# A change to a kernel

A Trainium2 kernel in raw Bass. Each change is traced through the code before it is run; then its result is given, and at the end why.

## The inputs

The reference program's inputs, by name, type and shape:

~~~text
x: float32 [384, 1024]
src: int32 [6528]
dst: int32 [6528]
edge_type_5: int32 [6528]
L0_gnn_edge_type_weights: float32 [4]
L0_gnn_wq: float32 [1024, 1024]
L0_gnn_bq: float32 [1024]
L0_gnn_wk: float32 [1024, 1024]
L0_gnn_bk: float32 [1024]
L0_gnn_wv: float32 [1024, 1024]
L0_gnn_bv: float32 [1024]
L0_gnn_wiq: float32 [1024, 1024]
L0_gnn_biq: float32 [1024]
L0_gnn_wik: float32 [1024, 1024]
L0_gnn_bik: float32 [1024]
L0_gnn_wiv: float32 [1024, 1024]
L0_gnn_biv: float32 [1024]
L0_gnn_wo: float32 [1024, 1024]
L0_gnn_bo: float32 [1024]
~~~

## The kernel

This version passes the check below. Parts that the changes do not touch are left out, as marked.

~~~python
from contextlib import ExitStack
import numpy as np
import concourse.bass as bass
from concourse import mybir
F32 = mybir.dt.float32
F32R = mybir.dt.float32r
F16 = mybir.dt.float16
BF16 = mybir.dt.bfloat16
I32 = mybir.dt.int32
ALU = mybir.AluOpType
ACT = mybir.ActivationFunctionType
P = 128
N = 384
F = 1024
H = 16
D = F // H
NT = N // P
KT = F // P
PAIRS = H // 2
E = 6528
ET = E // P
EG = 4
GROUPS = -(-ET // EG)
DST_ROW = 64
NW = 3 + 3 + 1
SLABS = NW * KT
HALF = 512
GS = F // HALF
KS = KT // GS
RAW = 3
RING = 4
AHEAD = RING - 1
EPS = 1e-5
LOW = -3.0e38
SCALE = 1.0 / float(np.sqrt(D))
UNWRITTEN = -1.0
assert SCALE == 0.125 and H * D == F and ET * P == E
V0, VV0, Q0, K0, QK0, O0 = 0, KT, 2 * KT, 3 * KT, 4 * KT, 6 * KT
BQ, BK, BV, BIQ, BIK, BIV = (n * KT for n in range(6))
WARM = [18, 4, 3]
TILES_AHEAD = 3
UNITS_FROM = 2
CHAIN = (NT + ET) // 2
LATE = CHAIN - NT
UNIT_ORDER = [6, 0, 7, 1, 8, 2, 9, 3, 10, 4, 11, 5, 12]
assert 2 * CHAIN == NT + ET and LATE == 6 * EG and sorted(UNIT_ORDER) == list(range(GROUPS))
LO_ALL = QK0 + TILES_AHEAD + 3
def tiles_of(group):
    return range(group * EG, min((group + 1) * EG, ET))
def gat_kernel(nc, slabs, x, edge_cols, edge_rows, edge_weights, biases, bo, out):
    with ExitStack() as ctx:
        def sb(name, shape, dt):
            return ctx.enter_context(nc.sbuf_tensor(name, shape, dt))
        def sem(name):
            return ctx.enter_context(nc.semaphore(name))
        x_sb = sb("x_sb", [P, NT, F], F32)
        a_hi = sb("a_hi", [P, KT, N], F32R)
        a_lo = sb("a_lo", [P, KT, N], F32R)
# ... lines 59 to 63 left out
        raw = sb("raw", [P, RAW, F], F32)
        w_hi = sb("w_hi", [P, RING, F], F32R)
# ... lines 66 to 70 left out
        work = sb("work", [P, NT * N + N], F32)
        prob = sb("prob", [P, 3, NT, N], F32)
        pt_hi = sb("pt_hi", [P, NT, N], F32R)
        pt_lo = sb("pt_lo", [P, NT, N], F32R)
        work2 = sb("work2", [P, NT * N + N], F32)
        bias = sb("bias", [P, 6 * KT], F32)
        cols_i = sb("cols_i", [P, 3, ET], I32)
        cols = sb("cols", [P, 2, ET], F32)
        rows_i = sb("rows_i", [ET, 2, P], I32)
        rows = sb("rows", [ET, 2, P], F32)
        key_row = sb("key_row", [ET, P], F32)
        key = sb("key", [P, ET], F32)
        later = sb("later", [P, ET], F32)
        junk = sb("junk", [P, 2, P], BF16)
        key_dump = sb("key_dump", [P, ET], F32)
        live = sb("live", [P, ET], F32)
        cell = sb("cell", [P, ET], I32)
        dump = sb("dump", [P, ET], F32)
        self_cell = sb("self_cell", [P, NT], I32)
# ... lines 90 to 95 left out
        ident = sb("ident", [P, P], F32)
# ... lines 97 to 99 left out
        mean_var = sb("mean_var", [P, NT, 2], F32)
        var_eps = sb("var_eps", [P, NT], F32)
        minus_half = sb("minus_half", [P, NT], F32)
        rstd = sb("rstd", [P, NT], F32)
        shift = sb("shift", [P, NT], F32)
# ... lines 105 to 116 left out
        cells = [nc.dram_tensor(f"cells{c}", (N * N + P, 1), F32) for c in range(2)]
        key_rows = nc.dram_tensor("key_rows", (1, E), F32)
        def key_copy(pos):
            first, n = [(work2, 0), (work2, 4), (work2, 8), (work, 0), (work, 4), (work, 8), (prob, 19), (prob, 23),
                        (prob, 3), (prob, 7), (prob, 11), (prob, 15), (prob, 0)][pos], len(tiles_of(UNIT_ORDER[pos])) * P
            flat = prob[:, :, :, :].rearrange("p a t n -> p (a t n)") if first[0] is prob else first[0]
            return flat[:, first[1] * P:first[1] * P + n]
        def cell_rows(c):
            return cells[c][0:N * N, :].rearrange("(t p n) a -> p t (n a)", p=P, n=N)
        bank = [ctx.enter_context(nc.psum_tensor(f"bank{i}", [P, HALF], F32)) for i in range(8)]
        h_bank = [bank[5], bank[4], bank[7], bank[6], bank[0], bank[1], bank[2], bank[5]]
        tile_bank = bank[3:5]
        v2_bank = [bank[5:8], bank[0:3]]
        pair_bank = bank[3]
        head_bank = bank[4]
        cut = HALF + HALF // 2
        out_pieces = [(0, n, slice(0, HALF), bank[b][:, :]) for n, b in enumerate((3, 2, 5))]
        out_pieces += [(1, n, slice(HALF, F), bank[b][:, :]) for n, b in enumerate((6, 0))]
        out_pieces += [(1, 2, slice(HALF, cut), bank[1][:, 0:cut - HALF]), (1, 2, slice(cut, F), bank[7][:, 0:F - cut])]
        edges_in, rows_in, small_in, y_in = sem("edges_in"), sem("rows_in"), sem("small_in"), sem("y_in")
        ew_in = sem("ew_in")
        x_in = [[sem(f"x_in{t}_{b}") for b in range(2)] for t in range(NT)]
        slab_in = [sem(f"slab_in{r}") for r in range(RAW)]
        const_step, iota_ok, above_ok = sem("const_step"), sem("iota_ok"), sem("above_ok")
        dump_ok, ident_ok, fill_ok = sem("dump_ok"), sem("ident_ok"), sem("fill_ok")
        edge_step, rows_ok, key_row_ok, keys_out, later_ok, value_ok = (
            sem("edge_step"), sem("rows_ok"), sem("key_row_ok"), sem("keys_out"), sem("later_ok"), sem("value_ok"))
        keys_in = [sem(f"keys_in{i}") for i in range(GROUPS)]
        value_step, live_ok, cell_ok = sem("value_step"), sem("live_ok"), sem("cell_ok")
        filled = sem("filled")
        scattered = [sem(f"scattered{c}") for c in range(2)]
        mask_in = sem("mask_in")
        sp_step, sp_in, sp_exp, sp_ln, sp_ok = sem("sp_step"), sem("sp_in"), sem("sp_exp"), sem("sp_ln"), sem("sp_ok")
        mask_step, mask_ok = sem("mask_step"), sem("mask_ok")
        stats_step, stats_agg, var_ok, rstd_ok, shift_ok, h_ok = (
            sem("stats_step"), sem("stats_agg"), sem("var_ok"), sem("rstd_ok"), sem("shift_ok"), sem("h_ok"))
        h_step, h_last_ok = sem("h_step"), sem("h_last_ok")
        h_turned, h_hi, h_lo = sem("h_turned"), sem("h_hi"), sem("h_lo")
        half_hi, half_lo, early_hi = sem("half_hi"), sem("half_lo"), sem("early_hi")
        slab_hi, slab_lo, slab_lo_dve, slab_used = sem("slab_hi"), sem("slab_lo"), sem("slab_lo_dve"), sem("slab_used")
        tile_hi, tile_lo = sem("tile_hi"), sem("tile_lo")
        v2_done, v2_hi, v2_lo = sem("v2_done"), sem("v2_hi"), sem("v2_lo")
        score_done, masked = sem("score_done"), sem("masked")
        exp_done, inv_ok, prob_ok = sem("exp_done"), sem("inv_ok"), sem("prob_ok")
        pt_done, pt_hi_ok, pt_lo_ok = sem("pt_done"), sem("pt_hi_ok"), sem("pt_lo_ok")
        head_done, half_ok, head_sum, head_hi, head_lo = (
            sem("head_done"), sem("half_ok"), sem("head_sum"), sem("head_hi"), sem("head_lo"))
        y_ok, out_done, out_ok, stored = sem("y_ok"), sem("out_done"), sem("out_ok"), sem("stored")
        def score_bank(c):
            return bank[(0, 1, 7, 2, 5, 6)[c]]
        def pt_bank(h, m):
            return bank[((0, 1, 7), (2, 5, 6))[h % 2 if h < H - 4 else 0][m]]
        block = ctx.enter_context(nc.Block())
        def tile_place(t):
            stage, j = t // KT, t % KT
            if stage < 3:
                hi, lo, b = [(b_hi, b_lo, BV), (b_hi, b_lo, BQ), (c_hi, c_lo, BK)][stage]
                return hi[:, j, :], lo[:, j, :], b + j, tile_bank[t % 2]
            pair = (t - 3 * KT) // 2
            hi, lo, b = [(q2_hi, q2_lo, BIQ), (k2_hi, k2_lo, BIK)][t % 2]
            return hi[:, pair % 2, :], lo[:, pair % 2, :], b + pair, bank[4] if t - 3 * KT in (1, 3) else pair_bank
        def split_place(s):
            j = s - O0 - KS
            if j < 0:
                return w_hi[:, s % RING, :], w_lo[:, s % RING, :]
            hi, lo = (b_hi, b_lo) if j < 3 else (c_hi, c_lo)
            part = slice(j % 3 * F, (j % 3 + 1) * F)
            return tuple(a[:, :, :].rearrange("p k n -> p (k n)")[:, part] for a in (hi, lo))
        def wait_split_place(eng, s):
            if s >= O0 + KS:
                eng.wait_ge(slab_used, O0)
            elif s >= RING:
                eng.wait_ge(slab_used, s - RING + 1)
        def lo_by_vector(s):
            return 2 <= s < LO_ALL
        def lo_count(s):
            return sum(lo_by_vector(r) == lo_by_vector(s) for r in range(s + 1))
        def wait_lo(eng, s):
            eng.wait_ge(slab_lo_dve if lo_by_vector(s) else slab_lo, lo_count(s))
        def slabs_of_step(j):
            return [range(38 + 2 * j, 39 + 2 * j), range(39 + 2 * j, 40 + 2 * j)] if j < PAIRS - 2 else [
                range(50 + 3 * (j - 6), 51 + 3 * (j - 6)), range(51 + 3 * (j - 6), 53 + 3 * (j - 6))]
        def chunk_at(j, n, x):
            return 6 * j + 2 * n + x
        def slab_of(t):
            return t if t < KT else t + KT
        def rows_of(h):
            own = (h % 2) * D
            return slice(own, own + D), slice(D - own, 2 * D - own)
# ... lines 206 to 208 left out
        def _(sp_eng):
            for t in range(NT):
                sp_eng.dma_start(x_sb[:, t, 0:HALF], x[t * P:(t + 1) * P, 0:HALF]).then_inc(x_in[t][0], 16)
            def load_keys(pos):
                unit = UNIT_ORDER[pos]
                part = key_rows[0:1, unit * EG * P:(unit * EG + len(tiles_of(unit))) * P]
                sp_eng.dma_start(key_copy(pos), part.to_broadcast([P, len(tiles_of(unit)) * P])).then_inc(
                    keys_in[pos], 16)
            for s in range(SLABS):
# ... lines 218 to 224 left out
                if s == 1:
# ... lines 226 to 228 left out
                    for i in range(2):
                        sp_eng.dma_start(rows_i[:, i, :], edge_rows[i * DST_ROW:i * DST_ROW + ET, :]).then_inc(rows_in, 16)
                    sp_eng.dma_start(cols_i[:], edge_cols).then_inc(edges_in, 16)
                if s == 2:
# ... lines 233 to 235 left out
                if s == 3:
                    sp_eng.wait_ge(key_row_ok, 1)
                    sp_eng.dma_start(key_rows[0, :].rearrange("(t e) -> t e", e=P), key_row[:]).then_inc(keys_out, 16)
                if 4 <= s < 4 + GROUPS:
                    if s == 4:
                        sp_eng.wait_ge(keys_out, 16)
                    elif s == 10:
                        sp_eng.wait_ge(filled, 32)
                    load_keys(s - 4)
                if s == Q0 + 2:
                    sp_eng.wait_ge(h_turned, KT)
                    sp_eng.wait_ge(later_ok, 3 * EG)
                    for t in range(NT):
                        sp_eng.dma_start(y[:, t, :], x[t * P:(t + 1) * P, :]).then_inc(y_in, 16)
# ... lines 250 to 255 left out
        def _(pool):
            nc.gpsimd.iota(iota[:], pattern=[[1, N]], base=0, channel_multiplier=0,
                           allow_small_or_imprecise_dtypes=True).then_inc(iota_ok, 1)
            nc.gpsimd.memset(above[:], 1.0).then_inc(const_step, 1)
            nc.gpsimd.memset(ident[:], 0.0).then_inc(const_step, 1)
            nc.gpsimd.memset(minus_half[:], -0.5).then_inc(const_step, 1)
            nc.gpsimd.iota(dump[:], pattern=[[0, ET]], base=N * N, channel_multiplier=1,
                           allow_small_or_imprecise_dtypes=True).then_inc(dump_ok, 1)
            for t in range(NT):
                nc.gpsimd.iota(self_cell[:, t:t + 1], pattern=[[0, 1]], base=t * P * (N + 1),
                               channel_multiplier=N + 1).then_inc(dump_ok, 1)
            pool.wait_ge(const_step, 3)
            nc.gpsimd.affine_select(out=above[:], in_=above[:], compare_op=ALU.is_gt, fill=0.0,
                                    base=0, pattern=[[1, P]], channel_multiplier=-1).then_inc(above_ok, 1)
            nc.gpsimd.affine_select(out=ident[:], in_=ident[:], compare_op=ALU.not_equal, fill=1.0,
                                    base=0, pattern=[[-1, P]], channel_multiplier=1).then_inc(ident_ok, 1)
            for c in range(2):
                nc.gpsimd.memset(prob[:, c], (LOW, UNWRITTEN)[c]).then_inc(fill_ok, 1)
            for t in range(NT):
                pool.wait_ge(var_ok, t + 1)
                nc.gpsimd.tensor_tensor(rstd[:, t:t + 1], var_eps[:, t:t + 1], minus_half[:, 0:1],
                                        ALU.pow).then_inc(rstd_ok, 1)
            def split_lo(s):
                pool.wait_ge(slab_hi, s)
                hi, lo = split_place(s)
                nc.gpsimd.tensor_tensor(lo, raw[:, s % RAW, :], hi.bitcast(F32), ALU.subtract).then_inc(slab_lo, 1)
            def pair_lo_part(pair):
                pool.wait_ge(head_hi, pair + 1)
                nc.gpsimd.tensor_tensor(a_lo[:, pair, :], head_out, a_hi[:, pair, :].bitcast(F32),
                                        ALU.subtract).then_inc(head_lo, 1)
            for b in range(2):
                half = slice(b * HALF, (b + 1) * HALF)
                pool.wait_ge((half_hi, early_hi)[b], 1)
                nc.gpsimd.tensor_tensor(w_lo[:, 0, half], raw[:, 0, half], w_hi[:, 0, half].bitcast(F32),
                                        ALU.subtract).then_inc((half_lo, slab_lo)[b], 1)
            def scatter(i, c):
                if i == 0:
                    pool.wait_ge(filled, 32)
                    pool.wait_ge(sp_ok, 1)
                    pool.wait_ge(dump_ok, 1 + NT)
                else:
                    pool.wait_ge(scattered[c], 16 * i)
                if c == 0 and i < NT:
                    nc.gpsimd.indirect_dma_start(
                        out=cells[0][:, :], out_offset=bass.IndirectOffsetOnAxis(ap=self_cell[:, i:i + 1], axis=0),
                        in_=sp[:, 1, 3:4], in_offset=None).then_inc(scattered[0], 16)
                    return
                t = i - NT if c == 0 else LATE + i
                pool.wait_ge(value_ok, 1)
                pool.wait_ge(cell_ok, UNIT_ORDER.index(t // EG) + 1)
                nc.gpsimd.indirect_dma_start(
                    out=cells[c][:, :], out_offset=bass.IndirectOffsetOnAxis(ap=cell[:, t:t + 1], axis=0),
                    in_=value[:, t:t + 1], in_offset=None).then_inc(scattered[c], 16)
            split_lo(1)
            pool.wait_ge(rows_in, 32)
            nc.gpsimd.tensor_copy(rows[:], rows_i[:]).then_inc(rows_ok, 1)
            pool.wait_ge(rows_ok, 1)
            nc.gpsimd.tensor_scalar(key_row[:], rows[:, 0, :], float(N), 0.0, ALU.mult, ALU.add).then_inc(rows_ok, 1)
            pool.wait_ge(rows_ok, 2)
            nc.gpsimd.tensor_tensor(key_row[:], key_row[:], rows[:, 1, :], ALU.add).then_inc(key_row_ok, 1)
            done = 0
            while done < 2 * CHAIN:
                scatter(done // 2, done % 2)
                done += 1
            for c in range(2):
                pool.wait_ge(scattered[c], 16 * CHAIN)
                pool.dma_start((mask, mask_late)[c], cell_rows(c)).then_inc(mask_in, 16)
            def norm_part(j, n):
                for x in range(2):
                    c = 2 * n + x
                    pool.wait_ge(inv_ok, chunk_at(j, n, x) + 1)
                    nc.gpsimd.tensor_scalar(probs[j % 2][x][:, n, :], probs[j % 2][x][:, n, :],
                                            row_inv[:, j % 2, c:c + 1], 1.0, ALU.mult, ALU.mult).then_inc(prob_ok, 1)
            for j in range(PAIRS):
                first, second = slabs_of_step(j)
# ... lines 331 to 340 left out
        def _(act):
            def split_hi(s):
                act.wait_ge(slab_in[s % RAW], 16 * (s // RAW + 1))
                wait_split_place(act, s)
                nc.scalar.activation(split_place(s)[0], raw[:, s % RAW, :], ACT.Copy).then_inc(slab_hi, 1)
            def tile_hi_part(t):
                hi, _, b, psum = tile_place(t)
                act.wait_ge(slab_used, slab_of(t) + 1)
                nc.scalar.activation(hi, psum[:, 0:N], ACT.Identity, bias=bias[:, b:b + 1]).then_inc(tile_hi, 1)
            def first_slab_hi():
                half = slice(0, HALF)
                act.wait_ge(slab_in[0], 16)
                nc.scalar.activation(w_hi[:, 0, half], raw[:, 0, half], ACT.Copy).then_inc(half_hi, 1)
            for t in range(NT):
                act.dma_start(x_sb[:, t, HALF:F], x[t * P:(t + 1) * P, HALF:F]).then_inc(x_in[t][1], 16)
            for t in range(NT):
                if t == NT - 1:
                    first_slab_hi()
                if t < NT - 1:
                    act.wait_ge(shift_ok, t + 1)
                    nc.scalar.activation(x_sb[:, t, :], x_sb[:, t, :], ACT.Relu, scale=rstd[:, t:t + 1],
                                         bias=shift[:, t:t + 1]).then_inc(h_ok, 1)
                else:
                    act.wait_ge(h_step, 1)
                    act.wait_ge(rstd_ok, NT)
                    for part in (slice(0, HALF // 2), slice(HALF // 2, HALF)):
                        nc.scalar.activation(x_sb[:, t, part], x_sb[:, t, part], ACT.Copy,
                                             scale=rstd[:, t:t + 1]).then_inc(h_ok, 1)
            for k in range(KT):
                act.wait_ge(h_turned, k + 1)
                nc.scalar.activation(a_hi[:, k, :], h_bank[k][:, 0:N], ACT.Copy).then_inc(h_hi, 1)
                if k == KT // 2:
                    split_hi(1)
            for s in range(2, AHEAD):
                split_hi(s)
            act.wait_ge(sp_in, 1)
            nc.scalar.activation(sp[:, 2, :], sp[:, 1, :], ACT.Exp).then_inc(sp_exp, 1)
            act.wait_ge(small_in, 16)
            for s in range(QK0 + TILES_AHEAD):
                if s < 2:
                    tile_hi_part(s)
# ... lines 382 to 391 left out
                elif s < Q0:
                    g, k = (s - VV0) // KS, (s - VV0) % KS
                    if k == KS - 1:
                        for t in range(NT):
# ... lines 396 to 400 left out
                            nc.scalar.activation(
                                v2[:, t, g * pairs:(g + 1) * pairs, 0:4:3, :],
                                v2_bank[g][t][:, :].rearrange("p (a b d) -> p a b d", b=2, d=D),
                                ACT.Copy).then_inc(v2_hi, 1)
                else:
                    tile_hi_part(s - KT)
            def pair_hi_part(pair):
                act.wait_ge(head_sum, 2 * pair + 2)
                nc.scalar.activation(a_hi[:, pair, :], head_out, ACT.Copy).then_inc(head_hi, 1)
            def exp_part(j, n):
                for x in range(2):
                    c = 2 * n + x
                    act.wait_ge(masked, chunk_at(j, n, x) + 1)
                    nc.scalar.activation(probs[j % 2][x][:, n, :], probs[j % 2][x][:, n, :], ACT.Exp, scale=-1.0,
                                         bias=neg_max[:, j % 2, c:c + 1],
                                         accum_out=row_sum[:, j % 2, c:c + 1]).then_inc(exp_done, 1)
            def pt_hi_part(h, m):
                act.wait_ge(pt_done, h * NT + m + 1)
                nc.scalar.activation(pt_hi[:, m, :], pt_bank(h, m)[:, 0:N], ACT.Copy).then_inc(pt_hi_ok, 1)
            def half_part(h):
                own, other = rows_of(h)
                act.wait_ge(head_done, h + 1)
                b = BIV + h // 2
                nc.scalar.activation(half_sum[own, :], head_bank[other, 0:N], ACT.Identity,
                                     bias=bias[own, b:b + 1]).then_inc(half_ok, 1)
# ... lines 426 to 456 left out
        def _(dve):
            def edge_keys():
                dve.wait_ge(edges_in, 16)
                nc.vector.tensor_copy(cols[:], cols_i[:, 0:2, :]).then_inc(edge_step, 1)
                nc.vector.tensor_scalar(type3[:], cols_i[:, 2, :], 3, None, ALU.add).then_inc(edge_step, 1)
                dve.wait_ge(edge_step, 2)
                nc.vector.scalar_tensor_tensor(key[:], cols[:, 0, :], float(N), cols[:, 1, :],
                                               op0=ALU.mult, op1=ALU.add).then_inc(edge_step, 1)
                nc.vector.tensor_scalar(cls_e[:], type3[:], 3, None, ALU.bitwise_and).then_inc(edge_step, 1)
                dve.wait_ge(dump_ok, 1)
                dve.wait_ge(edge_step, 4)
                nc.vector.tensor_tensor(key_dump[:], key[:], dump[:], ALU.subtract).then_inc(edge_step, 1)
            def edge_sign():
                dve.wait_ge(ew_in, 16)
                nc.vector.tensor_scalar(sp[:, 0, :], ew[:], -1.0, None, ALU.mult).then_inc(sp_step, 1)
                nc.vector.tensor_scalar(sp[:, 4, :], ew[:], 0.0, None, ALU.max).then_inc(sp_step, 1)
                dve.wait_ge(sp_step, 1)
                nc.vector.tensor_tensor(sp[:, 1, :], sp[:, 0, :], ew[:], ALU.min).then_inc(sp_in, 1)
            def shift_part(t):
                dve.wait_ge(rstd_ok, t + 1)
                nc.vector.scalar_tensor_tensor(shift[:, t:t + 1], mean_var[:, t, 0:1], -1.0, rstd[:, t:t + 1],
                                               op0=ALU.mult, op1=ALU.mult).then_inc(shift_ok, 1)
            def edge_unit_later(pos):
                tiles = tiles_of(UNIT_ORDER[pos])
                dve.wait_ge(keys_in[pos], 16)
                dve.wait_ge(above_ok, 1)
                for i, t in enumerate(tiles):
                    turn = pos * EG + i
                    if turn >= 2:
                        dve.wait_ge(later_ok, turn - 1)
                    nc.vector.scalar_tensor_tensor(
                        junk[:, turn % 2, :], key_copy(pos)[:, i * P:(i + 1) * P], key[:, t:t + 1], above[:],
                        op0=ALU.is_equal, op1=ALU.mult, accum_out=later[:, t:t + 1]).then_inc(later_ok, 1)
            def edge_unit_cells(pos):
                tiles = tiles_of(UNIT_ORDER[pos])
                a, b = tiles[0], tiles[-1] + 1
                dve.wait_ge(later_ok, min(pos * EG + EG, ET))
                nc.vector.scalar_tensor_tensor(live[:, a:b], later[:, a:b], 0.0, key_dump[:, a:b],
                                               op0=ALU.is_equal, op1=ALU.mult).then_inc(live_ok, 1)
                dve.wait_ge(live_ok, pos + 1)
                nc.vector.tensor_tensor(cell[:, a:b], live[:, a:b], dump[:, a:b], ALU.add).then_inc(cell_ok, 1)
            def edge_unit(pos):
                edge_unit_later(pos)
                edge_unit_cells(pos)
            def edge_values():
                dve.wait_ge(sp_ln, 1)
                dve.wait_ge(sp_step, 2)
                nc.vector.tensor_tensor(sp[:, 0, :], sp[:, 3, :], sp[:, 4, :], ALU.add).then_inc(sp_step, 1)
                dve.wait_ge(sp_step, 3)
                nc.vector.tensor_scalar(sp[:, 1, :], sp[:, 0, :], 1.0 / SCALE, None, ALU.mult).then_inc(sp_ok, 1)
                dve.wait_ge(sp_ok, 1)
                nc.vector.tensor_scalar(value_part[:, 0, :], cls_e[:], 0.0, sp[:, 1, 0:1], ALU.is_equal,
                                        ALU.mult).then_inc(value_step, 1)
                for c in range(1, 4):
                    last, into = value_part[:, (c - 1) % 2, :], value if c == 3 else value_part[:, c % 2, :]
                    dve.wait_ge(value_step, 2 * c - 1)
                    nc.vector.tensor_scalar(live[:], cls_e[:], float(c), sp[:, 1, c:c + 1], ALU.is_equal,
                                            ALU.mult).then_inc(value_step, 1)
                    dve.wait_ge(value_step, 2 * c)
                    nc.vector.tensor_tensor(into[:, :], live[:], last, ALU.add).then_inc(
                        value_step if c < 3 else value_ok, 1)
                dve.wait_ge(value_ok, 1)
            for t in range(NT):
                for b in range(2):
                    dve.wait_ge(x_in[t][b], 16)
                    nc.vector.bn_stats(stats[:, t, b, :], x_sb[:, t, b * HALF:(b + 1) * HALF]).then_inc(stats_step, 1)
                    if t >= 1 and b == 0:
                        shift_part(t - 1)
                dve.wait_ge(stats_step, 2 * (t + 1))
                nc.vector.bn_aggr(mean_var[:, t, :], stats[:, t, :, :]).then_inc(stats_agg, 1)
                dve.wait_ge(stats_agg, t + 1)
                nc.vector.tensor_scalar(var_eps[:, t:t + 1], mean_var[:, t, 1:2], EPS, None, ALU.add).then_inc(var_ok, 1)
            for b in range(2):
                h_last = x_sb[:, NT - 1, b * HALF:(b + 1) * HALF]
                nc.vector.tensor_scalar(h_last, h_last, mean_var[:, NT - 1, 0:1], 0.0, ALU.subtract,
                                        ALU.max).then_inc(h_step, 1)
            dve.wait_ge(rstd_ok, NT)
            dve.wait_ge(h_step, 2)
            nc.vector.tensor_scalar(h_last, h_last, rstd[:, NT - 1:NT], None, ALU.mult).then_inc(h_last_ok, 1)
            dve.wait_ge(slab_in[0], 16)
            nc.vector.tensor_copy(w_hi[:, 0, HALF:F], raw[:, 0, HALF:F]).then_inc(early_hi, 1)
            def tile_lo_part(t):
                hi, lo, b, psum = tile_place(t)
                dve.wait_ge(tile_hi, t + 1)
                nc.vector.scalar_tensor_tensor(lo, psum[:, 0:N], bias[:, b:b + 1], hi.bitcast(F32),
                                               op0=ALU.add, op1=ALU.subtract).then_inc(tile_lo, 1)
            def pair_lo_part(pair):
                dve.wait_ge(head_hi, pair + 1)
                nc.vector.tensor_tensor(a_lo[:, pair, :], head_out, a_hi[:, pair, :].bitcast(F32),
                                        ALU.subtract).then_inc(head_lo, 1)
            def split_lo(s):
                dve.wait_ge(slab_hi, s)
                hi, lo = split_place(s)
                nc.vector.tensor_tensor(lo, raw[:, s % RAW, :], hi.bitcast(F32), ALU.subtract).then_inc(slab_lo_dve, 1)
            def build_mask():
                dve.wait_ge(mask_in, 32)
                nc.vector.scalar_tensor_tensor(mask_part, mask_late, 0.0, mask, op0=ALU.is_lt,
                                               op1=ALU.mult).then_inc(mask_step, 1)
                dve.wait_ge(mask_step, 1)
                nc.vector.scalar_tensor_tensor(mask, mask_late, 0.0, mask_part, op0=ALU.max,
                                               op1=ALU.add).then_inc(mask_ok, 1)
            for k in range(KT):
                dve.wait_ge(h_hi, k + 1)
                nc.vector.tensor_tensor(a_lo[:, k, :], h_bank[k][:, 0:N], a_hi[:, k, :].bitcast(F32),
                                        ALU.subtract).then_inc(h_lo, 1)
            edge_sign()
            for s in range(2, AHEAD):
                split_lo(s)
            for s in range(QK0 + TILES_AHEAD):
                if s < 2:
                    tile_lo_part(s)
                if lo_by_vector(s + AHEAD):
                    split_lo(s + AHEAD)
                if s < VV0:
                    if s >= 2:
# ... lines 572 to 592 left out
            def max_part(j, n):
                for x in range(2):
                    c, at = 2 * n + x, chunk_at(j, n, x)
                    dve.wait_ge(score_done, at + 1)
                    if at == 0:
                        dve.wait_ge(mask_ok, 1)
                    if at == 6:
                        dve.wait_ge(y_ok, NT)
                    nc.vector.tensor_tensor_reduce(
                        out=probs[j % 2][x][:, n, :], in0=score_bank(c)[:, 0:N], in1=mask[:, n, :], scale=-SCALE,
                        scalar=3.4e38, op0=ALU.add, op1=ALU.min,
                        accum_out=neg_max[:, j % 2, c:c + 1]).then_inc(masked, 1)
            def inv_part(j, n):
                for x in range(2):
                    c = 2 * n + x
                    dve.wait_ge(exp_done, chunk_at(j, n, x) + 1)
                    nc.vector.reciprocal(row_inv[:, j % 2, c:c + 1], row_sum[:, j % 2, c:c + 1]).then_inc(inv_ok, 1)
            def pt_lo_part(h, m):
                dve.wait_ge(pt_hi_ok, h * NT + m + 1)
                nc.vector.tensor_tensor(pt_lo[:, m, :], pt_bank(h, m)[:, 0:N], pt_hi[:, m, :].bitcast(F32),
                                        ALU.subtract).then_inc(pt_lo_ok, 1)
            def head_part(h):
                own, _ = rows_of(h)
                dve.wait_ge(half_ok, h + 1)
                if h >= 2:
                    dve.wait_ge(head_lo, h // 2)
                nc.vector.tensor_tensor(head_out[own, :], head_bank[own, 0:N], half_sum[own, :],
                                        ALU.add).then_inc(head_sum, 1)
            def y_part(t):
                dve.wait_ge(y_in, 16 * (NT + 1))
                nc.vector.tensor_tensor(y[:, t, :], y[:, t, :], bo_sb, ALU.add).then_inc(y_ok, 1)
# ... lines 624 to 659 left out
            for i, (_, n, cols_out, psum) in enumerate(out_pieces):
                dve.wait_ge(out_done, i + 1)
                nc.vector.tensor_tensor(y[:, n, cols_out], psum, y[:, n, cols_out], ALU.add).then_inc(out_ok, 1)
        @block.tensor
        def _(pe):
            def products(psum, w, a, first, last):
                nc.tensor.matmul(psum, w[0], a[0], start=first, stop=False)
                nc.tensor.matmul(psum, w[1], a[0], start=False, stop=False)
                return nc.tensor.matmul(psum, w[0], a[1], start=False, stop=last)
            def split_slab(s):
                wait_lo(pe, s)
                return split_place(s)
            def tile(t, a_h, a_l, ks=range(KT)):
                hi, lo = split_slab(slab_of(t))
                if t > 3 * KT + 4:
                    pe.wait_ge(tile_lo, t)
                elif t >= 2:
                    pe.wait_ge(tile_lo, t - 1)
                psum = tile_place(t)[3]
                for k in ks:
# ... lines 680 to 682 left out
                if k == KT - 1:
                    mm.then_inc(slab_used, 1)
            def moving(s, base, a_h, a_l, banks, done):
                hi, lo = split_slab(s)
                g, part = (s - base) // KS, (s - base) % KS
                for n in range(NT):
# ... lines 689 to 692 left out
                                      k == 0, k == KT - 1)
                    if n == NT - 1:
                        mm.then_inc(slab_used, 1)
                    elif part == KS - 1:
                        mm.then_inc(done, 1)
            def warm(n):
                for _ in range(n):
                    nc.tensor.matmul(tile_bank[0][:, 0:N], above[:], iota[:], start=True, stop=True)
            def turn_h(k, t):
                mm = nc.tensor.transpose(h_bank[k][:, t * P:(t + 1) * P], x_sb[:, t, k * P:(k + 1) * P], ident[:])
                if t == NT - 1:
                    mm.then_inc(h_turned, 1)
            pe.wait_ge(iota_ok, 1)
            pe.wait_ge(above_ok, 1)
            warm(WARM[0])
            pe.wait_ge(ident_ok, 1)
            for t in range(NT - 1):
                pe.wait_ge(h_ok, t + 1)
                for k in range(KT - 1):
                    turn_h(k, t)
                warm(WARM[t + 1])
            for b in range(2):
                pe.wait_ge(h_ok, NT + b)
                for k in range(2 * b, 2 * b + 2):
                    turn_h(k, NT - 1)
            def first_tile():
                hi, lo = split_place(0)
                psum = tile_place(0)[3]
                pe.wait_ge(half_lo, 1)
                for k in range(KT):
                    c = slice(k * P, (k + 1) * P)
                    if k == KT // 2:
                        wait_lo(pe, 0)
                    pe.wait_ge(h_hi, k + 1)
                    nc.tensor.matmul(psum[:, 0:N], hi[:, c], a_hi[:, k, :], start=(k == 0), stop=False)
                    nc.tensor.matmul(psum[:, 0:N], lo[:, c], a_hi[:, k, :], start=False, stop=False)
                    if k == 0:
                        pe.wait_ge(h_last_ok, 1)
                        for late in range(KT // 2, KT - 1):
                            turn_h(late, NT - 1)
                    pe.wait_ge(h_lo, k + 1)
                    mm = nc.tensor.matmul(psum[:, 0:N], hi[:, c], a_lo[:, k, :], start=False, stop=(k == KT - 1))
                    if k == 0:
                        for t in range(NT):
                            turn_h(KT - 1, t)
                mm.then_inc(slab_used, 1)
            first_tile()
            for t in range(KT):
                if t >= 1:
                    tile(t, a_hi, a_lo)
            for s in range(VV0, Q0):
                if s - VV0 < KS:
                    pe.wait_ge(tile_lo, (s - VV0 + 1) * GS)
                moving(s, VV0, b_hi, b_lo, v2_bank, v2_done)
            for t in range(KT, 3 * KT):
                tile(t, a_hi, a_lo)
            def pair_tile(t, ks=range(KT)):
                if t % 2 == 0:
                    tile(t, b_hi, b_lo, ks)
                else:
                    tile(t, c_hi, c_lo, ks)
            def scores(j, n):
                turn, m = j % 2, slice(n * P, (n + 1) * P)
                if n == 0:
                    pe.wait_ge(tile_lo, 3 * KT + 2 * j + 2)
                    if j >= 1:
                        pe.wait_ge(masked, chunk_at(j - 1, NT - 1, 1) + 1)
                for p, (q, k) in enumerate(((q2_hi, k2_hi), (q2_hi, k2_lo), (q2_lo, k2_hi))):
                    for x in range(2):
# ... lines 762 to 764 left out
                        if p == 2:
                            mm.then_inc(score_done, 1)
            def turn_probs(h):
                pe.wait_ge(prob_ok, chunk_at(h // 2, NT - 1, h % 2) + 1)
                j, turn = h // 2 + 1, h % 2 if h < H - 4 else 0
                for m in range(NT):
                    if j < PAIRS:
                        pe.wait_ge(masked, chunk_at(j, (turn * NT + m) // 2, (turn * NT + m) % 2) + 1)
                    for n in range(NT):
                        mm = nc.tensor.transpose(pt_bank(h, m)[:, n * P:(n + 1) * P],
                                                 probs[h // 2 % 2][h % 2][:, n, m * P:(m + 1) * P], ident[:])
                    mm.then_inc(pt_done, 1)
            def heads_values(h):
                pair = h // 2
                if h >= 1:
                    pe.wait_ge(head_sum, h)
                else:
                    pe.wait_ge(tile_lo, 3 * KT + 4)
                for m in range(NT):
                    pe.wait_ge(pt_lo_ok, h * NT + m + 1)
                    w = v2[:, m, pair, 2 * (h % 2):2 * (h % 2) + 2, :]
                    nc.tensor.matmul(head_bank[:, 0:N], w, pt_hi[:, m, :], start=(m == 0), stop=False)
                    mm = nc.tensor.matmul(head_bank[:, 0:N], w, pt_lo[:, m, :], start=False, stop=(m == NT - 1))
                mm.then_inc(head_done, 1)
            def out_part(piece, ks):
                g, n, cols_out, psum = out_pieces[piece]
# ... lines 791 to 855 left out
def kernel(x, src, dst, edge_type_5, L0_gnn_edge_type_weights, L0_gnn_wq, L0_gnn_bq, L0_gnn_wk, L0_gnn_bk,
# ... lines 857 to 860 left out
    def stay(w):
        return np.asarray(w).reshape(KT, P, KT, P).transpose(0, 3, 2, 1).reshape(KT, P, F)
    def move(w):
        return np.asarray(w).reshape(GS, HALF, KS, GS, P).transpose(0, 2, 4, 3, 1).reshape(KT, P, F)
# ... lines 865 to 868 left out
    rows = np.zeros((P, P), edges[0].dtype)
# ... lines 870 to 879 left out
    args = [nc.dram_tensor(name, a.shape, mybir.dt.from_np(a.dtype), kind="ExternalInput").ap()
            for name, a in arrays.items()]
    out = nc.dram_tensor("out_y", (N, F), F32, kind="ExternalOutput").ap()
# ... lines 883 to 885 left out
~~~

## The check

Each version is built for the chip and then run in the instruction-level simulator with its race detector on. The run must end, and the outputs must be finite and agree with the reference within bounds. A version can fail by a data race, a semaphore race, a deadlock, NaN or inf, wrong values, a read of memory that it has not written, or a refusal by the build. The simulator fills memory that was never written with NaN and refuses most reads of bytes that still belong to an earlier tile. The race detector takes semaphore waits and drains, with what follows from them, as order. Queue order serves between TensorE's matmuls and transposes, except in the row-tile case below; on another engine it does not order a compute instruction's write after an earlier compute instruction's read, whatever the distance. It also counts as data races, when nothing orders them, two engines on one PSUM bank and 32-partition quadrant, reads included; two matmuls from different row tiles of one tiling mode into one bank and quadrant; and two Pool instructions in which different Q7 cores both read or both write the same 16 partitions, the cores being counted from each operand's start partition. A wait on an engine's compute instruction covers its earlier compute instructions. Most reads of SBUF or PSUM bytes last written under another tensor's name are refused, padding included.

## Change 1, to the kernel above

~~~diff
--- before.py
+++ after.py
@@ -77,7 +77,6 @@
         cols_i = sb("cols_i", [P, 3, ET], I32)
         cols = sb("cols", [P, 2, ET], F32)
         rows_i = sb("rows_i", [ET, 2, P], I32)
-        rows = sb("rows", [ET, 2, P], F32)
         key_row = sb("key_row", [ET, P], F32)
         key = sb("key", [P, ET], F32)
         later = sb("later", [P, ET], F32)
@@ -123,8 +122,11 @@
             return flat[:, first[1] * P:first[1] * P + n]
         def cell_rows(c):
             return cells[c][0:N * N, :].rearrange("(t p n) a -> p t (n a)", p=P, n=N)
-        bank = [ctx.enter_context(nc.psum_tensor(f"bank{i}", [P, HALF], F32)) for i in range(8)]
-        h_bank = [bank[5], bank[4], bank[7], bank[6], bank[0], bank[1], bank[2], bank[5]]
+        bank_low = ctx.enter_context(nc.psum_tensor("bank_low", [P, NT, HALF], F32))
+        bank = [bank_low[:, i, :] for i in range(NT)]
+        bank += [ctx.enter_context(nc.psum_tensor(f"bank{i}", [P, HALF], F32)) for i in range(NT, 8)]
+        slack = slice(N, HALF)
+        h_bank = [bank[5], bank[4], bank[7], bank[6], bank[0], bank[1], bank[2]]
         tile_bank = bank[3:5]
         v2_bank = [bank[5:8], bank[0:3]]
         pair_bank = bank[3]
@@ -139,8 +141,8 @@
         slab_in = [sem(f"slab_in{r}") for r in range(RAW)]
         const_step, iota_ok, above_ok = sem("const_step"), sem("iota_ok"), sem("above_ok")
         dump_ok, ident_ok, fill_ok = sem("dump_ok"), sem("ident_ok"), sem("fill_ok")
-        edge_step, rows_ok, key_row_ok, keys_out, later_ok, value_ok = (
-            sem("edge_step"), sem("rows_ok"), sem("key_row_ok"), sem("keys_out"), sem("later_ok"), sem("value_ok"))
+        edge_step, key_row_ok, keys_out, later_ok, value_ok = (
+            sem("edge_step"), sem("key_row_ok"), sem("keys_out"), sem("later_ok"), sem("value_ok"))
         keys_in = [sem(f"keys_in{i}") for i in range(GROUPS)]
         value_step, live_ok, cell_ok = sem("value_step"), sem("live_ok"), sem("cell_ok")
         filled = sem("filled")
@@ -167,6 +169,10 @@
         def pt_bank(h, m):
             return bank[((0, 1, 7), (2, 5, 6))[h % 2 if h < H - 4 else 0][m]]
         block = ctx.enter_context(nc.Block())
+        def turned_h(k):
+            return h_bank[k][:, 0:N] if k < KT - 1 else bank_low[:, :, slack]
+        def h_columns(a, k):
+            return a[:, k, :] if k < KT - 1 else a[:, k, :].rearrange("p (t n) -> p t n", n=P)
         def tile_place(t):
             stage, j = t // KT, t % KT
             if stage < 3:
@@ -272,9 +278,17 @@
             for c in range(2):
                 nc.gpsimd.memset(prob[:, c], (LOW, UNWRITTEN)[c]).then_inc(fill_ok, 1)
             for t in range(NT):
+                if t < NT - 1:
+                    pool.wait_ge(stats_agg, t + 1)
+                    nc.gpsimd.tensor_scalar(var_eps[:, t:t + 1], mean_var[:, t, 1:2], EPS, 0.0, ALU.add,
+                                            ALU.add).then_inc(var_ok, 1)
                 pool.wait_ge(var_ok, t + 1)
                 nc.gpsimd.tensor_tensor(rstd[:, t:t + 1], var_eps[:, t:t + 1], minus_half[:, 0:1],
                                         ALU.pow).then_inc(rstd_ok, 1)
+                if t < NT - 1:
+                    pool.wait_ge(rstd_ok, t + 1)
+                    nc.gpsimd.tensor_scalar(shift[:, t:t + 1], mean_var[:, t, 0:1], rstd[:, t:t + 1], -1.0, ALU.mult,
+                                            ALU.mult).then_inc(shift_ok, 1)
             def split_lo(s):
                 pool.wait_ge(slab_hi, s)
                 hi, lo = split_place(s)
@@ -283,6 +297,7 @@
                 pool.wait_ge(head_hi, pair + 1)
                 nc.gpsimd.tensor_tensor(a_lo[:, pair, :], head_out, a_hi[:, pair, :].bitcast(F32),
                                         ALU.subtract).then_inc(head_lo, 1)
+            pool.wait_ge(h_last_ok, 2)
             for b in range(2):
                 half = slice(b * HALF, (b + 1) * HALF)
                 pool.wait_ge((half_hi, early_hi)[b], 1)
@@ -307,12 +322,6 @@
                     out=cells[c][:, :], out_offset=bass.IndirectOffsetOnAxis(ap=cell[:, t:t + 1], axis=0),
                     in_=value[:, t:t + 1], in_offset=None).then_inc(scattered[c], 16)
             split_lo(1)
-            pool.wait_ge(rows_in, 32)
-            nc.gpsimd.tensor_copy(rows[:], rows_i[:]).then_inc(rows_ok, 1)
-            pool.wait_ge(rows_ok, 1)
-            nc.gpsimd.tensor_scalar(key_row[:], rows[:, 0, :], float(N), 0.0, ALU.mult, ALU.add).then_inc(rows_ok, 1)
-            pool.wait_ge(rows_ok, 2)
-            nc.gpsimd.tensor_tensor(key_row[:], key_row[:], rows[:, 1, :], ALU.add).then_inc(key_row_ok, 1)
             done = 0
             while done < 2 * CHAIN:
                 scatter(done // 2, done % 2)
@@ -363,13 +372,13 @@
                 else:
                     act.wait_ge(h_step, 1)
                     act.wait_ge(rstd_ok, NT)
-                    for part in (slice(0, HALF // 2), slice(HALF // 2, HALF)):
-                        nc.scalar.activation(x_sb[:, t, part], x_sb[:, t, part], ACT.Copy,
-                                             scale=rstd[:, t:t + 1]).then_inc(h_ok, 1)
+                    part = slice(0, HALF // 2)
+                    nc.scalar.activation(x_sb[:, t, part], x_sb[:, t, part], ACT.Copy,
+                                         scale=rstd[:, t:t + 1]).then_inc(h_ok, 1)
             for k in range(KT):
                 act.wait_ge(h_turned, k + 1)
-                nc.scalar.activation(a_hi[:, k, :], h_bank[k][:, 0:N], ACT.Copy).then_inc(h_hi, 1)
-                if k == KT // 2:
+                nc.scalar.activation(h_columns(a_hi, k), turned_h(k), ACT.Copy).then_inc(h_hi, 1)
+                if k == KT // 2 - 1:
                     split_hi(1)
             for s in range(2, AHEAD):
                 split_hi(s)
@@ -472,10 +481,6 @@
                 nc.vector.tensor_scalar(sp[:, 4, :], ew[:], 0.0, None, ALU.max).then_inc(sp_step, 1)
                 dve.wait_ge(sp_step, 1)
                 nc.vector.tensor_tensor(sp[:, 1, :], sp[:, 0, :], ew[:], ALU.min).then_inc(sp_in, 1)
-            def shift_part(t):
-                dve.wait_ge(rstd_ok, t + 1)
-                nc.vector.scalar_tensor_tensor(shift[:, t:t + 1], mean_var[:, t, 0:1], -1.0, rstd[:, t:t + 1],
-                                               op0=ALU.mult, op1=ALU.mult).then_inc(shift_ok, 1)
             def edge_unit_later(pos):
                 tiles = tiles_of(UNIT_ORDER[pos])
                 dve.wait_ge(keys_in[pos], 16)
@@ -520,21 +525,20 @@
                 for b in range(2):
                     dve.wait_ge(x_in[t][b], 16)
                     nc.vector.bn_stats(stats[:, t, b, :], x_sb[:, t, b * HALF:(b + 1) * HALF]).then_inc(stats_step, 1)
-                    if t >= 1 and b == 0:
-                        shift_part(t - 1)
                 dve.wait_ge(stats_step, 2 * (t + 1))
                 nc.vector.bn_aggr(mean_var[:, t, :], stats[:, t, :, :]).then_inc(stats_agg, 1)
-                dve.wait_ge(stats_agg, t + 1)
-                nc.vector.tensor_scalar(var_eps[:, t:t + 1], mean_var[:, t, 1:2], EPS, None, ALU.add).then_inc(var_ok, 1)
+                if t == NT - 1:
+                    dve.wait_ge(stats_agg, NT)
+                    nc.vector.tensor_scalar(var_eps[:, t:t + 1], mean_var[:, t, 1:2], EPS, None, ALU.add).then_inc(var_ok, 1)
             for b in range(2):
                 h_last = x_sb[:, NT - 1, b * HALF:(b + 1) * HALF]
                 nc.vector.tensor_scalar(h_last, h_last, mean_var[:, NT - 1, 0:1], 0.0, ALU.subtract,
                                         ALU.max).then_inc(h_step, 1)
             dve.wait_ge(rstd_ok, NT)
             dve.wait_ge(h_step, 2)
-            nc.vector.tensor_scalar(h_last, h_last, rstd[:, NT - 1:NT], None, ALU.mult).then_inc(h_last_ok, 1)
-            dve.wait_ge(slab_in[0], 16)
-            nc.vector.tensor_copy(w_hi[:, 0, HALF:F], raw[:, 0, HALF:F]).then_inc(early_hi, 1)
+            for part in (slice(HALF // 2, HALF), slice(HALF, F)):
+                h_last = x_sb[:, NT - 1, part]
+                nc.vector.tensor_scalar(h_last, h_last, rstd[:, NT - 1:NT], None, ALU.mult).then_inc(h_last_ok, 1)
             def tile_lo_part(t):
                 hi, lo, b, psum = tile_place(t)
                 dve.wait_ge(tile_hi, t + 1)
@@ -557,8 +561,15 @@
                                                op1=ALU.add).then_inc(mask_ok, 1)
             for k in range(KT):
                 dve.wait_ge(h_hi, k + 1)
-                nc.vector.tensor_tensor(a_lo[:, k, :], h_bank[k][:, 0:N], a_hi[:, k, :].bitcast(F32),
+                nc.vector.tensor_tensor(h_columns(a_lo, k), turned_h(k), h_columns(a_hi, k).bitcast(F32),
                                         ALU.subtract).then_inc(h_lo, 1)
+                if k == 0:
+                    dve.wait_ge(slab_in[0], 16)
+                    nc.vector.tensor_copy(w_hi[:, 0, HALF:F], raw[:, 0, HALF:F]).then_inc(early_hi, 1)
+                if k == KT // 2:
+                    dve.wait_ge(rows_in, 32)
+                    nc.vector.scalar_tensor_tensor(key_row[:], rows_i[:, 0, :], float(N), rows_i[:, 1, :],
+                                                   op0=ALU.mult, op1=ALU.add).then_inc(key_row_ok, 1)
             edge_sign()
             for s in range(2, AHEAD):
                 split_lo(s)
@@ -699,7 +710,8 @@
                 for _ in range(n):
                     nc.tensor.matmul(tile_bank[0][:, 0:N], above[:], iota[:], start=True, stop=True)
             def turn_h(k, t):
-                mm = nc.tensor.transpose(h_bank[k][:, t * P:(t + 1) * P], x_sb[:, t, k * P:(k + 1) * P], ident[:])
+                place = h_bank[k][:, t * P:(t + 1) * P] if k < KT - 1 else bank[t][:, slack]
+                mm = nc.tensor.transpose(place, x_sb[:, t, k * P:(k + 1) * P], ident[:])
                 if t == NT - 1:
                     mm.then_inc(h_turned, 1)
             pe.wait_ge(iota_ok, 1)
@@ -708,33 +720,38 @@
             pe.wait_ge(ident_ok, 1)
             for t in range(NT - 1):
                 pe.wait_ge(h_ok, t + 1)
-                for k in range(KT - 1):
+                for k in range(KT):
                     turn_h(k, t)
                 warm(WARM[t + 1])
-            for b in range(2):
-                pe.wait_ge(h_ok, NT + b)
-                for k in range(2 * b, 2 * b + 2):
-                    turn_h(k, NT - 1)
+            pe.wait_ge(h_ok, NT)
+            for k in range(2):
+                turn_h(k, NT - 1)
+            pe.wait_ge(h_last_ok, 1)
+            for k in range(2, KT // 2):
+                turn_h(k, NT - 1)
             def first_tile():
                 hi, lo = split_place(0)
-                psum = tile_place(0)[3]
-                pe.wait_ge(half_lo, 1)
+                psum = tile_place(0)[3][:, 0:N]
+                def product(w, a, k, last=False):
+                    return nc.tensor.matmul(psum, w[:, k * P:(k + 1) * P], a[:, k, :], start=(k == 0 and w is hi and a is a_hi),
+                                            stop=last)
                 for k in range(KT):
-                    c = slice(k * P, (k + 1) * P)
                     if k == KT // 2:
                         wait_lo(pe, 0)
                     pe.wait_ge(h_hi, k + 1)
-                    nc.tensor.matmul(psum[:, 0:N], hi[:, c], a_hi[:, k, :], start=(k == 0), stop=False)
-                    nc.tensor.matmul(psum[:, 0:N], lo[:, c], a_hi[:, k, :], start=False, stop=False)
+                    product(hi, a_hi, k)
+                    if k >= 2:
+                        product(lo, a_hi, k)
                     if k == 0:
-                        pe.wait_ge(h_last_ok, 1)
-                        for late in range(KT // 2, KT - 1):
+                        pe.wait_ge(h_last_ok, 2)
+                        for late in range(KT // 2, KT):
                             turn_h(late, NT - 1)
                     pe.wait_ge(h_lo, k + 1)
-                    mm = nc.tensor.matmul(psum[:, 0:N], hi[:, c], a_lo[:, k, :], start=False, stop=(k == KT - 1))
-                    if k == 0:
-                        for t in range(NT):
-                            turn_h(KT - 1, t)
+                    mm = product(hi, a_lo, k, k == KT - 1)
+                    if k == 1:
+                        pe.wait_ge(half_lo, 1)
+                        for early in range(2):
+                            product(lo, a_hi, early)
                 mm.then_inc(slab_used, 1)
             first_tile()
             for t in range(KT):
~~~

### Trace

1. Hunks in order.
- `rows` in SBUF is removed.
- Banks 0 to 2 become one tensor `bank_low` [P, 3, 512]. `h_bank` loses its eighth entry. `slack` is columns 384:512.
- Semaphore `rows_ok` is removed.
- `turned_h` and `h_columns` give k = 7 its views.
- Pool computes `var_eps` and `shift` for t = 0 and 1, touching `stats_agg`, `var_ok`, `rstd_ok` and `shift_ok`.
- Pool waits `h_last_ok` 2 before the slab 0 remainder.
- Pool's three `key_row` instructions are removed.
- ACT scales only columns 0:256 of the last tile. `split_hi(1)` moves to k = 3.
- DVE loses `shift_part`, and computes `var_eps` only for t = 2. It scales two parts with `h_last_ok`.
- DVE does `early_hi` after k = 0 and `key_row` after k = 4.
- PE's `turn_h` puts k = 7 in the slack of bank t. The last-tile turns and the `first_tile` products are reordered.

2. PSUM space. `bank_low` takes 3 × 2 KiB and the five others take 2 KiB each, so 16 KiB in all. Each `bank_low[:, i, :]` is exactly one bank. `bank[i]` remains usable for later `bank[b][:, :]` slices with the partition dimension first. SBUF only shrinks.

3. Views for k = 7. `bank_low[:, :, slack]` is [P, 3, 128]. `a_hi[:, 7, :]` rearranged with n=128 is also [P, 3, 128]. Tile t's transpose lands in bank t, and the view reads it back as block t. Shapes and order agree.

4. Do the k = 7 transposes damage k = 4 to 6? `turn_h(4..6, t)` uses columns t*128 up to 383 of banks 0 to 2, and k = 7 uses 384:512. A transpose may clear the bank's written bits, but clears no data, and none of these accumulates. The running group of `first_tile` is in `tile_bank[0]`, bank 3, and bank 3 is absent from `h_bank`. Data stay intact.

5. The Pool statistics chain. For t = 0 Pool runs:
`pool.wait_ge(stats_agg, t + 1)`, then `nc.gpsimd.tensor_scalar(var_eps[:, t:t + 1], ...).then_inc(var_ok, 1)`, then `pool.wait_ge(var_ok, t + 1)`, then the pow.
So the wait is for `var_ok` 1 at t = 0, 2 at t = 1 and 3 at t = 2. The increments are Pool, Pool, and one from DVE: `if t == NT - 1: ... .then_inc(var_ok, 1)`.

6. Can the DVE increment meet Pool's waits for 1 or 2? The question is what DVE waits on before it. Its loop holds `x_in[t][b]`, `stats_step` 2, 4, 6, and `stats_agg` 3. All `x_in` come from DMAs that SP and ACT issue at the start of their streams. The others are its own. The removed `shift_part(t - 1)` carried `dve.wait_ge(rstd_ok, t + 1)`, which had tied DVE to Pool. Now no wait on Pool precedes the third `var_ok` increment.
Pool could still be at its memsets of `prob` while DVE finishes all three tiles. Then `var_ok` is 1 from DVE, and Pool's wait for 1 passes without its own `var_eps[:, 0:1]` complete. At t = 1 a count of 2 can likewise be Pool's first plus DVE's.
In the old code all three increments were DVE's, in sequence. Now different increments can meet one wait, and DVE's increment is unordered with Pool's waits for 1 and 2. This is a semaphore race independent of the actual timing.
Consequence for data: the pow of column 0 may read what the preceding Pool instruction has not finished writing.

7. `shift` on Pool. It waits `rstd_ok` t + 1, incremented only by Pool. `mean_var` column t is covered by `stats_agg`. The formula is mean × rstd × −1, the same product. Operands are SBUF, and the scalar is a [P, 1] column. ACT's `shift_ok` wait also covers the earlier `rstd`.

8. Last tile. DVE writes columns 0:512 (`h_step` 1) and 512:1024 (`h_step` 2). ACT waits `h_step` 1 and `rstd_ok` 3 for columns 0:256, and DVE takes 256:512 and 512:1024 after `h_step` 2. The parts are disjoint. `h_ok` now totals 3, and PE waits `h_ok` 3 for k = 0 and 1, `h_last_ok` 1 for k = 2 and 3, and `h_last_ok` 2 for k = 4 to 7. Each read has its writer.

9. Bank sharing on k = 6 and 7. After `h_last_ok` 2, PE runs `turn_h(4,2)` in bank 0, `(5,2)` in bank 1, `(6,2)` in bank 2, and `(7,2)` in bank 2 slack. `h_turned` reaches 7 after `(6,2)`. ACT at k = 6 does `act.wait_ge(h_turned, k + 1)`, 7, then reads bank 2 columns 0:384. `(7,2)` writes the same bank in the same quadrants. Does anything order them? In its k loop ACT's earlier waits are `h_turned` up to 6 and `slab_in[1]`, which the printed lines do not tie to PE. PE waits nothing from ACT k = 6 before `(7,2)`. The two are unordered.
The Trainium skill's PSUM page says that accesses to different columns of one bank and quadrant still collide, so this is a second fault, a bank conflict. At k = 4 and 5 the banks read are 0 and 1, while PE has left them.

10. `first_tile` products. k = 0: hi·a_hi with start, then hi·a_lo. k = 1: hi·a_hi, hi·a_lo, then after `half_lo` 1 lo·a_hi for 0 and 1. k = 2 to 7: all three. The total is 24 products, with stop on the last, and nothing is missing.
`half_lo` covers w_lo columns 0:512, hence k 0 to 3. `wait_lo(pe, 0)` at k = 4 covers the rest.

11. Deadlock check. Pool waits `h_last_ok` 2, which needs `rstd_ok` 3, done earlier on Pool. `early_hi` on DVE needs `h_hi` 1, which needs `h_turned` 1, which needs only `h_ok` 3. PE at k = 0 needs `h_lo` 1, issued before `early_hi`. Pool's `slab_lo` for b = 1 needs `early_hi`. No cycle appears.

12. `key_row`. DVE reads `rows_i` after `rows_in` 32 and computes row × 384 + column in one instruction, below 2^24. Nothing names the SBUF tensor `rows` or `rows_ok` in the printed lines. SP's wait on `key_row_ok` follows the sole writer.

13. Ranking. The `var_ok` race lies in the normalisation statistics, before any last-tile transpose. The bank 2 conflict comes later, at k = 6. Both follow from absent order rather than from a particular schedule. The forecast is that the check first refuses the version over `var_ok`, whose waits for 1 and 2 can be met by either Pool's or DVE's increment. The bank 2 conflict is the alternative report.

Verdict before the run: it fails with a semaphore race (chance of passing: 4 in 100).

### Result

The version failed with a semaphore race.

~~~text
SemaphoreRace: DVE (I-1273) increments semaphore 154:var_ok from 2 to 3 and is not ordered after Pool (I-233)'s wait for it >= 1, which can be met by Pool (I-231) (incremented it to 1) and also by this update: on hardware the wait may pass after either.
~~~

## Trying a fix

Step 6 found this. Pool's I-233 waits for `var_ok` 1; Pool's I-231 meets it, but so can DVE's unordered I-1273. `rstd_ok` 2 must precede I-1273. Step 9's bank 2 conflict is mended too, as are ACT's k = 7 reads beside DVE's of banks 0 to 2.

~~~diff
--- before.py
+++ after.py
@@ -377,5 +377,7 @@
                                          scale=rstd[:, t:t + 1]).then_inc(h_ok, 1)
             for k in range(KT):
-                act.wait_ge(h_turned, k + 1)
+                act.wait_ge(h_turned, k + 1 if k < KT - 2 else KT)
+                if k == KT - 1:
+                    act.wait_ge(h_lo, KT - 1)
                 nc.scalar.activation(h_columns(a_hi, k), turned_h(k), ACT.Copy).then_inc(h_hi, 1)
                 if k == KT // 2 - 1:
@@ -530,4 +532,5 @@
                 if t == NT - 1:
                     dve.wait_ge(stats_agg, NT)
+                    dve.wait_ge(rstd_ok, NT - 1)
                     nc.vector.tensor_scalar(var_eps[:, t:t + 1], mean_var[:, t, 1:2], EPS, None, ALU.add).then_inc(var_ok, 1)
             for b in range(2):
~~~

Pool raises `rstd_ok` to 2 only after its waits for `var_ok` 1 and 2, so DVE's increment follows both. At k = 6 ACT waits for `h_turned` 8, past the last bank 2 transpose; at k = 7 it waits for `h_lo` 7, past DVE's reads. DVE reaches 7 with `h_hi` 7 and `rows_in` 32, neither needing ACT's k = 7, so no cycle appears. Left-out uses of `h_lo` or the banks remain the main risk. Chance of passing: 87 in 100.

The patched version passed the check.

The run confirms that the three edits together pass the check; no chip ran the patched version. The wait for `rstd_ok` 2 puts DVE's last increment after Pool's waits for 1 and 2, so it cures the fault. That wait is sufficient, but the text before the run is too strict in saying that `rstd_ok` 2 must precede I-1273: a DVE wait for `var_ok` 2 would order the increment after the two that Pool's waits count, and that is enough. The chosen wait gives up letting DVE's last `var_eps` run ahead of Pool; a semaphore of its own for that increment would keep this. Neither ACT edit was tested alone. Besides the two waits that the forecast names, DVE also waits for `slab_in[0]`, a load that needs nothing of ACT's k = 7.

## Why change 1 failed

The rule is the check's: an increment that a wait did not count, but that could also help to meet it, has to be ordered after that wait, or after the increments that the wait counted. In the passing kernel all three increments of `var_ok` were DVE's, in sequence.

Chip harm is unclear. An early pass removes only the wait between two Pool instructions on the same partitions. The Trainium skill's GPSIMD page names the stale read for partitions that a different core wrote.

The trace in hindsight. Step 6 decided it: it listed DVE's waits, found none on Pool after `shift_part` went, and named the waits for 1 and 2. Recounted: 24 products, `h_ok` total 3, `h_turned` 7 after `(6,2)`.

Step 9's second fault, `(7,2)` writing the slack of bank 2 while ACT reads bank 2 for k = 6, follows from the printed lines, but no run showed it alone. The same holds for a pair that the trace did not list: ACT's k = 7 reads banks 0 to 2, with nothing printed to order it after DVE's reads of them for k = 4 to 6. The patched version orders both pairs, and its pass does not tell which of them the check would have reported. Steps 9 and 12 speak for printed lines only, as some are left out.

To carry over. When part of a counted step moves to another engine, list every increment of its semaphore by engine. Then check, for each wait below the total, that the other engine's increment, if the wait does not count it, is still ordered after that wait or after the increments that the wait counts, above all when a removed helper carried the wait that linked them. When a view comes to span several PSUM banks, list every other engine's access to each of them as well.
